# A change to a kernel

A Trainium2 kernel in Tile for eight cores. Each change is traced through the code before it is run; then its result is given, and at the end why.

## The reference

~~~python
import numpy as np
import jax
import jax.numpy as jnp
def _softmax(x, axis=-1):
    return jax.nn.softmax(x, axis=axis)
def _gelu(x):
    return jax.nn.gelu(x, approximate=True)
def _silu(x):
    return jax.nn.silu(x)
def _sigmoid(x):
    return jax.nn.sigmoid(x)
def _layernorm(x, axis=-1, eps=1e-05):
    m = jnp.mean(x, axis=axis, keepdims=True)
    v = jnp.var(x, axis=axis, keepdims=True)
    return (x - m) / jnp.sqrt(v + eps)
def _scatter_add(tgt, idx, src, axis=0):
    return tgt.at[idx].add(src)
def _segment_sum(src, seg, n):
    return jax.ops.segment_sum(src, seg, n)
kernel_name = 'mk_cond_resid_d2_seqx_r4_062244'
def setup_float32(seed: int=0):
    np.random.seed(seed)
    _w = jnp.asarray
    def _rec_inputs():
        import jax
        import jax.numpy as jnp
        _rk = jax.random.key(0)
        x = -0.000125 + 0.9999 * jax.random.normal(jax.random.fold_in(_rk, 1), (8, 512, 256), jnp.float32)
        _lenS = 512 - jax.random.randint(jax.random.fold_in(_rk, 7), (8,), 0, max(1, 512 // 4) + 1, jnp.int32)
        _lenS2 = 512 - jax.random.randint(jax.random.fold_in(_rk, 8), (8,), 0, max(1, 512 // 4) + 1, jnp.int32)
        cond_1024 = -0.00493535 + 1.00056 * jax.random.normal(jax.random.fold_in(_rk, 11), (8, 256), jnp.float32)
        return (x, cond_1024)
    x, cond_1024 = _rec_inputs()
    def _L0_cond_setup():
        import jax, jax.numpy as jnp
        import numpy as np
        import math
        D = 256
        H = 256
        key = jax.random.key(0)
        k1, k2, k3, k4 = jax.random.split(key, 4)
        x = jax.random.normal(k1, (64, 128, D), dtype=jnp.float32)
        h0 = jax.random.normal(k2, (64, H), dtype=jnp.float32)
        Wx = jax.random.normal(k3, (D, 4 * H), dtype=jnp.float32) / math.sqrt(D)
        Wh = jax.random.normal(k4, (H, 4 * H), dtype=jnp.float32) / math.sqrt(H)
        b = jnp.zeros((4 * H,), dtype=jnp.float32)
        return {'x': x, 'h0': h0, 'Wx': Wx, 'Wh': Wh, 'b': b}
    _L0_cond_all = _L0_cond_setup()
    _L0_cond_in = {k: v for k, v in _L0_cond_all.items() if k in ('Wx', 'Wh', 'b')}
    del _L0_cond_all
    def _L1_cond_setup():
        import jax, jax.numpy as jnp
        import numpy as np
        INPUT_DIM = 256
        LATENT_DIM = 256
        key = jax.random.key(0)
        ks = jax.random.split(key, 8)
        B, T = (64, 128)
        concat_dim = INPUT_DIM + LATENT_DIM
        s = lambda fan_in: 1.0 / np.sqrt(fan_in)
        return {'x': jax.random.normal(ks[0], (B, T, INPUT_DIM), dtype=jnp.float32), 'h0': jax.random.normal(ks[1], (B, LATENT_DIM), dtype=jnp.float32), 'w_W': jax.random.uniform(ks[2], (concat_dim, 2 * LATENT_DIM), jnp.float32, -s(concat_dim), s(concat_dim)), 'w_b': jax.random.uniform(ks[3], (2 * LATENT_DIM,), jnp.float32, -s(concat_dim), s(concat_dim)), 'wx_W': jax.random.uniform(ks[4], (INPUT_DIM, LATENT_DIM), jnp.float32, -s(INPUT_DIM), s(INPUT_DIM)), 'wx_b': jax.random.uniform(ks[5], (LATENT_DIM,), jnp.float32, -s(INPUT_DIM), s(INPUT_DIM)), 'wh_W': jax.random.uniform(ks[6], (LATENT_DIM, LATENT_DIM), jnp.float32, -s(LATENT_DIM), s(LATENT_DIM)), 'wh_b': jax.random.uniform(ks[7], (LATENT_DIM,), jnp.float32, -s(LATENT_DIM), s(LATENT_DIM))}
    _L1_cond_all = _L1_cond_setup()
    _L1_cond_in = {k: v for k, v in _L1_cond_all.items() if k in ('w_W', 'w_b', 'wx_W', 'wx_b', 'wh_W', 'wh_b')}
    del _L1_cond_all
    return {'x': x, 'cond_1024': cond_1024, 'L0_cond_Wx': _L0_cond_in['Wx'], 'L0_cond_Wh': _L0_cond_in['Wh'], 'L0_cond_b': _L0_cond_in['b'], 'L1_cond_w_W': _L1_cond_in['w_W'], 'L1_cond_w_b': _L1_cond_in['w_b'], 'L1_cond_wx_W': _L1_cond_in['wx_W'], 'L1_cond_wx_b': _L1_cond_in['wx_b'], 'L1_cond_wh_W': _L1_cond_in['wh_W'], 'L1_cond_wh_b': _L1_cond_in['wh_b']}
def reference_float32(x, cond_1024, L0_cond_Wx, L0_cond_Wh, L0_cond_b, L1_cond_w_W, L1_cond_w_b, L1_cond_wx_W, L1_cond_wx_b, L1_cond_wh_W, L1_cond_wh_b):
    import jax
    import jax.numpy as jnp
    def _L0_cond_ref(x, h0, Wx, Wh, b):
        import jax, jax.numpy as jnp
        import numpy as np
        import math
        D = 256
        H = 256
        Hdim = h0.shape[1]
        xW = jnp.einsum('ntd,dk->ntk', x, Wx) + b
        c0 = jnp.zeros_like(h0)
        def step(carry, xw_t):
            prev_h, prev_c = carry
            a = xw_t + prev_h @ Wh
            i = jax.nn.sigmoid(a[:, :Hdim])
            f = jax.nn.sigmoid(a[:, Hdim:2 * Hdim])
            o = jax.nn.sigmoid(a[:, 2 * Hdim:3 * Hdim])
            g = jnp.tanh(a[:, 3 * Hdim:])
            next_c = f * prev_c + i * g
            next_h = o * jnp.tanh(next_c)
            return ((next_h, next_c), next_h)
        xW_t = jnp.swapaxes(xW, 0, 1)
        _, hs = jax.lax.scan(step, (h0, c0), xW_t)
        hn = jnp.swapaxes(hs, 0, 1)
        return hn
    def _L1_cond_ref(x, h0, w_W, w_b, wx_W, wx_b, wh_W, wh_b):
        import jax, jax.numpy as jnp
        import numpy as np
        INPUT_DIM = 256
        LATENT_DIM = 256
        xT = jnp.swapaxes(x, 0, 1)
        def step(h, x_t):
            fused = jax.nn.sigmoid(jnp.concatenate([x_t, h], axis=-1) @ w_W + w_b)
            hidden_state, output_state = jnp.split(fused, 2, axis=-1)
            memory_state = x_t @ wx_W + wx_b + hidden_state * (h @ wh_W + wh_b)
            h_new = output_state * h + (1.0 - output_state) * jnp.tanh(memory_state)
            return (h_new, h_new)
        _, hs = jax.lax.scan(step, h0, xT)
        return jnp.swapaxes(hs, 0, 1)
    x = x + _L0_cond_ref(x, cond_1024, L0_cond_Wx, L0_cond_Wh, L0_cond_b)
    x = x + _L1_cond_ref(x, cond_1024, L1_cond_w_W, L1_cond_w_b, L1_cond_wx_W, L1_cond_wx_b, L1_cond_wh_W, L1_cond_wh_b)
    return x
_drawn_inputs = setup_float32
def setup_float32(seed=0):
    import zlib
    import numpy as np
    out = dict(_drawn_inputs(seed))
    spreads = {'L0_cond_b': (0.0, 0.1)}
    factors = {'L1_cond_w_b': 8.0, 'L1_cond_wh_b': 3.902}
    for name, (base, spread) in spreads.items():
        noise = np.random.default_rng([zlib.crc32(name.encode()), seed]).standard_normal(out[name].shape)
        drawn = base * np.exp(spread * noise) if base else spread * noise
        out[name] = jnp.asarray(drawn.astype(out[name].dtype))
    for name, factor in factors.items():
        out[name] = (out[name] * factor).astype(out[name].dtype)
    return out
def setup_inputs():
    return {k: jnp.asarray(v).astype(jnp.bfloat16) for k, v in setup_float32(0).items()}
def reference(**inputs):
    out = reference_float32(**{k: v.astype(jnp.float32) for k, v in inputs.items()})
    return jax.tree.map(lambda v: v.astype(jnp.bfloat16), out)
~~~

## The kernel

This version passes the check below. Lines that stand in the diff are not repeated here, as marked.

~~~python
# ... lines 1 to 5 stand in the diff
I32 = mybir.dt.int32
ACT = mybir.ActivationFunctionType
ALU = mybir.AluOpType
AX = mybir.AxisListType
ET = mybir.EngineType
T, D = 512, 256
# ... lines 12 to 17 stand in the diff
    return {
        "x": (("core_a", "core_b", "hbm"), None, None),
        "cond_1024": (("core_a", "core_b", "hbm"), None),
    }
def kernel(tc, ins, outs):
    nc = tc.nc
    out = outs[0]
    x, cond = ins["x"], ins["cond_1024"]
    with ExitStack() as es:
        pool = es.enter_context(tc.sbuf_pool(name="const", bufs=1))
        sb = es.enter_context(tc.sbuf_pool(name="work", bufs=3))
        ps = es.enter_context(tc.psum_pool(name="ps", bufs=1))
        xt = pool.tile([128, 4, D], BF, name="xt")
        wx0 = pool.tile([128, 2, 1024], BF, name="wx0")
        wh0 = pool.tile([128, 2, 1024], BF, name="wh0")
# ... lines 33 to 80 stand in the diff
            tps = []
            for k in range(2):
                tp = ps.tile([128, 4, 128], BF, name=f"tp{k}", tag="gi"[k])
                for j in range(4):
                    nc.tensor.transpose(tp[:, j], xt[:, j, k * 128:(k + 1) * 128], idt[:])
                tps.append(tp)
            for hs in range(2):
# ... lines 88 to 141 stand in the diff
                    b[gname] = ps.tile([128, 2, N], F32, name=f"p{gname}", tag=gname)
                    m = GATE[gname]
                    inject(b[gname][:], xW[:, s, m:m + 2, :])
# ... lines 145 to 217 stand in the diff
                    if gru:
# ... lines 219 to 313 stand in the diff
~~~

## The check

Each version is built for the chip and then run in the instruction-level simulator with its race detector on. The run must end, and the outputs must be finite and agree with the reference within bounds. A version can fail by a data race, a semaphore race, a deadlock, NaN or inf, wrong values, a read of memory that it has not written, or a refusal by the build. The simulator fills memory that was never written with NaN and refuses most reads of bytes that still belong to an earlier tile. Tile gives a tile its slot at its first write; tiles of one tag take their slots in the order in which the code first writes them, while other ready work may be reordered; a deadlock over slots is found when the kernel is built.

## Change 1, to the kernel above

~~~diff
--- before.py
+++ after.py
@@ -1,5 +1,5 @@
 from contextlib import ExitStack
-from concourse import mybir
+from concourse import bass, mybir
 from concourse.masks import make_identity
 BF = mybir.dt.bfloat16
 F32 = mybir.dt.float32
@@ -12,6 +12,7 @@
 L = 8
 N = T // L
 SWEEPS = 3
+G0 = 3
 TOL = 2.0 ** -8
 GROUPS = [list(range(8))]
 def input_shard_spec():
@@ -33,48 +34,54 @@
         w1 = pool.tile([128, 4, 512], BF, name="w1")
         wx1 = pool.tile([128, 2, 256], BF, name="wx1")
         wh1 = pool.tile([128, 2, 256], BF, name="wh1")
-        rowsA = pool.tile([10, 128], BF, name="rowsA")
+        rowsA = pool.tile([8, 128], BF, name="rowsA")
         rowsB = pool.tile([8, 128], BF, name="rowsB")
+        rowsC = pool.tile([2, 128], BF, name="rowsC")
         idt = pool.tile([128, 128], BF, name="idt")
         make_identity(nc, idt[:])
         warm = pool.tile([128, 1], F32, name="warm")
         zeros = pool.tile([128, 128], BF, name="zeros")
         nc.vector.memset(zeros[:], 0.0)
         nc.vector.memset(warm[:], 0.0)
-        nc.scalar.activation(warm[:], warm[:], ACT.Sigmoid)
-        row = lambda n: ins[n].rearrange("(m p) -> m p", p=128)
+        row = lambda a: a.rearrange("(m p) -> m p", p=128)
         WX = ins["L0_cond_Wx"].rearrange("(k p) m -> p k m", p=128)
-        with tc.manual_schedule(engines={ET.SP}):
+        with tc.manual_schedule(engines={ET.SP, ET.Activation}):
+            nc.scalar.dma_start(out=rowsA[:], in_=row(ins["L0_cond_b"]))
+            nc.scalar.activation(warm[:], warm[:], ACT.Sigmoid)
             nc.sync.dma_start(out=xt[:], in_=x[0].rearrange("(p j) d -> p j d", j=4))
-            nc.sync.dma_start(out=rowsA[0:8, :], in_=row("L0_cond_b"))
+            nc.sync.dma_start(out=wx0[:, :, 512:], in_=WX[:, :, 512:])
             nc.sync.dma_start(out=wx0[:, :, 0:512], in_=WX[:, :, 0:512])
-            nc.sync.dma_start(out=rowsA[8:10, :], in_=cond[0].rearrange("(m p) -> m p", p=128))
-            nc.sync.dma_start(out=wx0[:, :, 512:], in_=WX[:, :, 512:])
             nc.sync.dma_start(out=wh0[:], in_=ins["L0_cond_Wh"].rearrange("(k p) m -> p k m", p=128))
-            nc.sync.dma_start(out=rowsB[0:4, :], in_=row("L1_cond_w_b"))
-            nc.sync.dma_start(out=rowsB[4:6, :], in_=row("L1_cond_wx_b"))
-            nc.sync.dma_start(out=rowsB[6:8, :], in_=row("L1_cond_wh_b"))
+            nc.sync.dma_start(out=rowsC[:], in_=row(cond[0]))
+            nc.sync.dma_start(out=rowsB[0:2, :], in_=row(ins["L1_cond_w_b"])[0:2])
+            nc.sync.dma_start(out=rowsB[2:4, :], in_=row(ins["L1_cond_wh_b"]))
+            nc.sync.dma_start(out=rowsB[4:6, :], in_=row(ins["L1_cond_wx_b"]))
+            nc.sync.dma_start(out=rowsB[6:8, :], in_=row(ins["L1_cond_w_b"])[2:4])
             nc.sync.dma_start(out=w1[:], in_=ins["L1_cond_w_W"].rearrange("(k p) m -> p k m", p=128))
             nc.sync.dma_start(out=wx1[:], in_=ins["L1_cond_wx_W"].rearrange("(k p) m -> p k m", p=128))
             nc.sync.dma_start(out=wh1[:], in_=ins["L1_cond_wh_W"].rearrange("(k p) m -> p k m", p=128))
-        ones = pool.tile([128, 1], F32, name="ones")
+        ones = pool.tile([128, 1], BF, name="ones")
         nc.gpsimd.memset(ones[:], 1.0)
         xT = pool.tile([128, 2, L, N], BF, name="xT")
         xW = pool.tile([128, L, 8, N], BF, name="xW")
-        bA = pool.tile([128, 10], F32, name="bA")
-        bB = pool.tile([128, 8], F32, name="bB")
-        GB = pool.tile([128, 8, N], BF, name="GB")
-        HB = [pool.tile([128, 2, N + 2], BF, name=f"HB{p}") for p in range(SWEEPS + 1)]
-        GH = [pool.tile([128, 2, N + 2], BF, name=f"GH{p}") for p in range(SWEEPS + 1)]
-        CB = [pool.tile([128, 2, N + 2], BF, name=f"CB{p}") for p in range(SWEEPS + 1)]
+        ind = pool.tile([8, 8, 128], BF, name="ind")
+        HB, GH, CB = ([None] + [pool.tile([128, 2, N + 2], BF, name=f"{n}{p}") for p in range(1, SWEEPS + 1)]
+                      for n in ("HB", "GH", "CB"))
         START, END = slice(1, N + 1), slice(2, N + 2)
-        Y = [pool.tile([128, D], BF, name=f"Y{q}") for q in range(4)]
-        every = [pool.tile([128, 8, D], BF, name=f"every{q}") for q in range(4)]
+        Y = [pool.tile([N, D], BF, name=f"Y{s}") for s in range(L)]
+        every = [pool.tile([N, 8, D], BF, name=f"every{s}") for s in range(L)]
+        mx = pool.tile([1, 1], F32, name="mx")
+        mxs = pool.tile([1, 8], F32, name="mxs")
+        sl = lambda m: slice(m * 128, (m + 1) * 128)
+        GATE = {"g": 6, "i": 0, "f": 2, "o": 4}
+        def mm(dst, w, rhs):
+            nc.tensor.matmul(dst, w, rhs, start=False, stop=True, skip_group_check=True)
+        def inject(dst, src, w=None):
+            nc.tensor.matmul(dst, idt[:] if w is None else w, src, start=True, stop=False, skip_group_check=True)
         with tc.manual_schedule(engines={ET.PE, ET.Activation, ET.DVE}):
-            for t in (HB[0], GH[0], CB[0]):
-                nc.vector.memset(t[:, :, 2:], 0.0)
-            for p in range(SWEEPS + 1):
-                nc.vector.memset(CB[p][:, :, 1:2], 0.0)
+            nc.vector.tensor_copy(ind[:], idt[0:8, 0:8].unsqueeze(2).to_broadcast([8, 8, 128]))
+            for p in range(1, SWEEPS + 1):
+                nc.gpsimd.memset(CB[p][:, :, 1:2], 0.0)
             wt = ps.tile([128, 128], F32, name="wt", tag="o")
             for i in range(24):
                 nc.tensor.matmul(wt[:], zeros[:], zeros[:], start=True, stop=True)
@@ -88,54 +95,23 @@
                 for k in range(2):
                     eng = nc.vector.tensor_copy if k == 0 else nc.scalar.copy
                     eng(xT[:, k, hs * 4:hs * 4 + 4, :], tps[k][:].rearrange("p j (c h) -> p h j c", h=2)[:, hs])
-            bt = ps.tile([128, 10], BF, name="bt", tag="f")
-            nc.tensor.transpose(bt[:], rowsA[:], idt[:10, :10])
-            nc.vector.tensor_copy(bA[:], bt[:])
-            for p in range(SWEEPS + 1):
-                nc.gpsimd.tensor_copy(HB[p][:, :, 1:2], bA[:, 8:10].unsqueeze(2))
-                nc.gpsimd.tensor_copy(GH[p][:, :, 1:2], bA[:, 8:10].unsqueeze(2))
-            def x_part(quarter, half, tag, eng):
-                pt = ps.tile([128, 4, 2, N], F32, name="pt", tag=tag)
+            blocks = {}
+            def x_part(quarter, half, tag):
+                pt = blocks[quarter, half] = ps.tile([128, 4, 2, N], F32, name="pt", tag=tag)
+                inject(pt[:], ind[:, 4 * half:4 * half + 4, :], rowsA[:])
                 st = slice(2 * quarter, 2 * quarter + 2)
-                for j in range(4):
-                    m = 4 * half + j
+                for j in (2, 3, 0, 1) if half else range(4):
                     for k in range(2):
-                        nc.tensor.matmul(pt[:, j], wx0[:, k, m * 128:(m + 1) * 128], xT[:, k, st, :],
-                                         start=(k == 0), stop=(k == 1))
-                dst = xW[:, st, 4 * half:4 * half + 4, :]
-                if eng == "v":
-                    nc.vector.tensor_tensor(
-                        dst.rearrange("p s m c -> p m s c").rearrange("p m s c -> p m s c"), pt[:],
-                        bA[:, 4 * half:4 * half + 4].unsqueeze(2).unsqueeze(3).to_broadcast([128, 4, 2, N]), ALU.add)
-                else:
-                    for j in range(4):
-                        m = 4 * half + j
-                        nc.scalar.activation(xW[:, st, m, :], pt[:, j], ACT.Identity, bias=bA[:, m:m + 1])
-            x_part(0, 0, "R", "v")
-            x_part(1, 0, "QP", "s")
-            x_part(0, 1, "z", "v")
-            x_part(1, 1, "t", "v")
-            def gru_bias():
-                bt2 = ps.tile([128, 8], BF, name="bt2", tag="t")
-                nc.tensor.transpose(bt2[:], rowsB[:], idt[:8, :8])
-                nc.vector.tensor_copy(bB[:], bt2[:])
-                for m, col in enumerate((0, 1, 6, 7, 4, 5, 2, 3)):
-                    nc.gpsimd.tensor_copy(GB[:, m], bB[:, col:col + 1].to_broadcast([128, N]))
-            def later(tick):
-                if tick == 0:
-                    gru_bias()
-                    x_part(2, 0, "R", "v")
-                    x_part(2, 1, "QP", "v")
-                elif tick == 1:
-                    x_part(3, 0, "t", "v")
-                elif tick == 2:
-                    x_part(3, 1, "t", "v")
-            def mm(dst, w, rhs):
-                nc.tensor.matmul(dst, w, rhs, start=False, stop=True, skip_group_check=True)
-            def inject(dst, src):
-                nc.tensor.matmul(dst, idt[:], src, start=True, stop=False, skip_group_check=True)
-            sl = lambda m: slice(m * 128, (m + 1) * 128)
-            GATE = {"g": 6, "i": 0, "f": 2, "o": 4}
+                        mm(pt[:, j], wx0[:, k, sl(4 * half + j)], xT[:, k, st, :])
+            def evac(eng, quarter, half, e=slice(0, 2)):
+                dst = xW[:, 2 * quarter + e.start:2 * quarter + e.stop, 4 * half:4 * half + 4, :].rearrange("p s m c -> p m s c")
+                (nc.vector.tensor_copy if eng == "v" else nc.scalar.copy)(dst, blocks[quarter, half][:, :, e, :])
+            def given():
+                ct = ps.tile([128, 2], BF, name="ct", tag="R")
+                nc.tensor.transpose(ct[:], rowsC[:], idt[:2, :2])
+                nc.vector.tensor_copy(HB[1][:, :, 1:2], ct[:].unsqueeze(2))
+                for B in (HB[2], HB[3], GH[1], GH[2], GH[3]):
+                    nc.gpsimd.tensor_copy(B[:, :, 1:2], HB[1][:, :, 1:2])
             def inject_lstm(s):
                 b = {}
                 for gname in "gifo":
@@ -145,73 +121,129 @@
                 return b
             def inject_r():
                 R = ps.tile([128, 2, N], F32, name="R", tag="R")
-                inject(R[:], GB[:, 0:2])
+                inject(R[:], ind[:, 0:2, 0:N], rowsB[:])
                 return R
-            def run(steps, emit_y, extra=None):
-                n = len(steps)
-                banks = inject_lstm(steps[0][0])
-                x2 = pend = R = None
-                for tick in range(n + 1):
-                    lstm, gru = tick < n, tick > 0
+            tile = lambda name: sb.tile([128, 2, N], BF, name=name)
+            steps = []
+            st = (None, None, None)
+            for p in range(SWEEPS):
+                if p > 0:
+                    st = tuple(B[p][:, :, START] for B in (HB, CB, GH))
+                for s in range(L):
+                    if s == L - 1:
+                        new = tuple(B[p + 1][:, :, END] for B in (HB, CB, GH))
+                    else:
+                        new = tuple(tile(n)[:] for n in ("hn", "cn", "gn"))
+                    if p == 0 and s < G0:
+                        new = (new[0], new[1], None)
+                    steps.append((s, st, new, p == SWEEPS - 1, p > 0 or s >= G0))
+                    st = new
+            cnt = [None]
+            def gap(d, *srcs):
+                for i, B in srcs:
+                    dd = sb.tile([128, 2, N - 1], BF, name="dd")
+                    d2 = sb.tile([128, 2, N - 1], BF, name="d2")
+                    nc.vector.tensor_tensor(dd[:], B[SWEEPS - 1][:, :, 2:N + 1], B[SWEEPS][:, :, 2:N + 1], ALU.subtract)
+                    nc.vector.tensor_tensor(d2[:], dd[:], dd[:], ALU.mult)
+                    for k in range(2):
+                        nc.tensor.matmul(d[:, i], ones[:], d2[:, k], start=(k == 0), stop=(k == 1), skip_group_check=True)
+            def send(cc, s, tp, copy):
+                copy(Y[s][:], tp[:])
+                inc = cc.remote_dma_broadcast_einops(every[s][:], Y[s][:], remote_sem=cc.sems[s], repeat="R p d -> S p R d")
+                cc.wait_inc(cc.sems[s], inc, acquire=[every[s][:]])
+                nc.sync.dma_start(out=out.rearrange("r (c s) d -> s c r d", s=L)[s], in_=every[s][:])
+            x_part(0, 1, "QP")
+            x_part(0, 0, "R")
+            x_part(1, 0, "z")
+            x_part(1, 1, "t")
+            nt = len(steps)
+            with tc.collective(replica_groups=GROUPS, shared_outs=[e[:] for e in every] + [mxs[:]], sems=L + 1) as cc:
+                banks = x2 = pend = R = None
+                for tick in range(nt + 1):
+                    lstm = tick < nt
+                    gru = tick > 0 and steps[tick - 1][4]
+                    last = not lstm
                     if lstm:
-                        s, (h, c), (hn, cn), _, _, _ = steps[tick]
-                        for gname in "gifo":
-                            for m in range(2):
-                                for k in range(2):
-                                    mm(banks[gname][:, m], wh0[:, k, sl(GATE[gname] + m)], h[:, k])
+                        s, (h, c, _), (hn, cn, _), _, _ = steps[tick]
+                        if h is None:
+                            bank = lambda n: blocks[0, GATE[n] // 4][:, GATE[n] % 4:GATE[n] % 4 + 2, 0, :]
+                            names = "gio"
+                        else:
+                            bank = lambda n: banks[n][:]
+                            names = "gifo"
+                            for n in names:
+                                for m in range(2):
+                                    for k in range(2):
+                                        mm(banks[n][:, m], wh0[:, k, sl(GATE[n] + m)], h[:, k])
                         gt = {}
-                        for gname in "gifo":
-                            gt[gname] = sb.tile([128, 2, N], BF, name=f"s{gname}")
-                            nc.scalar.activation(gt[gname][:], banks[gname][:], ACT.Tanh if gname == "g" else ACT.Sigmoid)
+                        for n in names:
+                            gt[n] = tile(f"s{n}")
+                            nc.scalar.activation(gt[n][:], bank(n), ACT.Tanh if n == "g" else ACT.Sigmoid)
                     if pend is not None:
                         pend()
                         pend = None
+                    if tick == 0:
+                        evac("v", 0, 1, slice(1, 2))
                     if lstm:
-                        t1 = sb.tile([128, 2, N], BF, name="t1")
-                        t2 = sb.tile([128, 2, N], BF, name="t2")
-                        nc.vector.tensor_tensor(t1[:], gt["i"][:], gt["g"][:], ALU.mult)
-                        nc.vector.tensor_tensor(t2[:], gt["f"][:], c, ALU.mult)
-                        nc.vector.tensor_tensor(cn, t1[:], t2[:], ALU.add)
+                        if c is None:
+                            nc.vector.tensor_tensor(cn, gt["i"][:], gt["g"][:], ALU.mult)
+                        else:
+                            t1, t2 = tile("t1"), tile("t2")
+                            nc.vector.tensor_tensor(t1[:], gt["i"][:], gt["g"][:], ALU.mult)
+                            nc.vector.tensor_tensor(t2[:], gt["f"][:], c, ALU.mult)
+                            nc.vector.tensor_tensor(cn, t1[:], t2[:], ALU.add)
+                    if tick == 0:
+                        evac("v", 0, 0, slice(1, 2))
+                    elif tick == 1:
+                        evac("v", 0, 0, slice(0, 1))
+                    elif tick == 3:
+                        given()
                     if gru:
-                        s1, _, _, g, gn, y = steps[tick - 1]
+                        s1, (_, _, g), (_, _, gn), emit, _ = steps[tick - 1]
                         if R is None:
                             R = inject_r()
                         for m in range(2):
                             for k in range(2):
                                 mm(R[:, m], w1[:, k, sl(m)], x2[:, k])
                         QP = ps.tile([128, 4, N], F32, name="QP", tag="QP")
-                        inject(QP[:], GB[:, 2:6])
+                        inject(QP[:], ind[:, 2:6, 0:N], rowsB[:])
                         for m in range(2):
                             for k in range(2):
                                 mm(QP[:, 2 + m], wx1[:, k, sl(m)], x2[:, k])
                         Z = ps.tile([128, 2, N], F32, name="Z", tag="z")
-                        inject(Z[:], GB[:, 6:8])
-                        for m in range(2):
-                            for k in range(2):
-                                mm(R[:, m], w1[:, 2 + k, sl(m)], g[:, k])
-                        for m in range(2):
-                            for k in range(2):
-                                mm(QP[:, m], wh1[:, k, sl(m)], g[:, k])
+                        inject(Z[:], ind[:, 6:8, 0:N], rowsB[:])
+                        if g is not None:
+                            for m in range(2):
+                                for k in range(2):
+                                    mm(R[:, m], w1[:, 2 + k, sl(m)], g[:, k])
+                            for m in range(2):
+                                for k in range(2):
+                                    mm(QP[:, m], wh1[:, k, sl(m)], g[:, k])
                         for m in range(2):
                             for k in range(2):
                                 mm(Z[:, m], w1[:, k, sl(2 + m)], x2[:, k])
-                        for m in range(2):
-                            for k in range(2):
-                                mm(Z[:, m], w1[:, 2 + k, sl(2 + m)], g[:, k])
-                        rr = sb.tile([128, 2, N], BF, name="rr")
+                        if g is not None:
+                            for m in range(2):
+                                for k in range(2):
+                                    mm(Z[:, m], w1[:, 2 + k, sl(2 + m)], g[:, k])
+                        rr = tile("rr")
                         nc.scalar.activation(rr[:], R[:], ACT.Sigmoid)
                         R = None
-                    if extra is not None:
-                        extra(tick)
+                    if last:
+                        cnt[0] = ps.tile([1, 3, N - 1], F32, name="cnt", tag="g")
+                        yt = ps.tile([N, 2, 128], F32, name="yt", tag="t")
+                        for k in range(2):
+                            nc.tensor.matmul(yt[:, k], x2[:, k], idt[:], start=True, stop=False, skip_group_check=True)
+                        gap(cnt[0], (0, HB))
                     if lstm:
-                        th = sb.tile([128, 2, N], BF, name="th")
+                        th = tile("th")
                         nc.scalar.activation(th[:], cn, ACT.Tanh)
                     if gru:
-                        z = sb.tile([128, 2, N], BF, name="z")
+                        z = tile("z")
                         nc.scalar.activation(z[:], Z[:], ACT.Sigmoid)
-                        rq = sb.tile([128, 2, N], BF, name="rq")
+                        rq = tile("rq")
                         nc.vector.tensor_tensor(rq[:], rr[:], QP[:, 0:2], ALU.mult)
-                    if tick + 1 < n:
+                    if tick + 1 < nt:
                         banks = inject_lstm(steps[tick + 1][0])
                     if lstm and gru:
                         R = inject_r()
@@ -219,95 +251,128 @@
                         mm(QP[:, 2:4], idt[:], rq[:])
                     if lstm:
                         nc.vector.tensor_tensor(hn, gt["o"][:], th[:], ALU.mult)
-                        x2n = sb.tile([128, 2, N], BF, name="x2")
-                        nc.vector.tensor_tensor(x2n[:], xT[:, :, s, :], hn, ALU.add)
+                        if tick + 1 <= nt and steps[tick][4]:
+                            x2n = tile("x2")
+                            nc.vector.tensor_tensor(x2n[:], xT[:, :, s, :], hn, ALU.add)
+                    if tick == 0:
+                        evac("s", 1, 0)
+                        evac("v", 1, 1)
+                        evac("v", 0, 1, slice(0, 1))
+                    elif tick == 1:
+                        x_part(2, 1, "QP")
+                        x_part(2, 0, "R")
+                        evac("s", 2, 1)
+                        evac("v", 2, 0)
+                    elif tick == 2:
+                        x_part(3, 0, "z")
+                        x_part(3, 1, "t")
+                        evac("s", 3, 0)
+                        evac("v", 3, 1)
                     if gru:
-                        tm = sb.tile([128, 2, N], BF, name="tm")
+                        tm = tile("tm")
                         nc.scalar.activation(tm[:], QP[:, 2:4], ACT.Tanh)
-                        u = sb.tile([128, 2, N], BF, name="u")
+                        u = tile("u")
                         nc.vector.tensor_scalar(u[:], z[:], -1.0, 1.0, ALU.mult, ALU.add)
-                        zh = sb.tile([128, 2, N], BF, name="zh")
-                        nc.vector.tensor_tensor(zh[:], z[:], g, ALU.mult)
-                        def pend(u=u, tm=tm, zh=zh, gn=gn, y=y, x2=x2, s1=s1):
-                            ut = sb.tile([128, 2, N], BF, name="ut")
+                        zh = None
+                        if g is not None:
+                            zh = tile("zh")
+                            nc.vector.tensor_tensor(zh[:], z[:], g, ALU.mult)
+                        if last:
+                            for k in range(2):
+                                nc.tensor.matmul(yt[:, k], zh[:, k], idt[:], start=False, stop=False, skip_group_check=True)
+                            gap(cnt[0], (1, CB))
+                        def pend(u=u, tm=tm, zh=zh, gn=gn, x2=x2, s1=s1, emit=emit, last=last):
+                            if zh is None:
+                                nc.vector.tensor_tensor(gn, u[:], tm[:], ALU.mult)
+                                return
+                            ut = tile("ut")
                             nc.vector.tensor_tensor(ut[:], u[:], tm[:], ALU.mult)
+                            if last:
+                                for k in range(2):
+                                    mm(yt[:, k], ut[:, k], idt[:])
                             nc.vector.tensor_tensor(gn, zh[:], ut[:], ALU.add)
-                            if y is not None:
-                                eng = nc.vector if s1 == L - 1 else nc.gpsimd
-                                eng.tensor_tensor(y[:, :, s1 % 2, :], x2[:], gn, ALU.add)
-                    if lstm:
+                            if emit and not last:
+                                y = tile("y")
+                                nc.gpsimd.tensor_tensor(y[:], x2[:], gn, ALU.add)
+                                ys[s1] = y
+                    if tick > 1 and steps[tick - 2][3]:
+                        s2 = steps[tick - 2][0]
+                        tp = ps.tile([N, D], BF, name="tpo", tag="t" if lstm else "f")
+                        for k in range(2):
+                            nc.tensor.transpose(tp[:, k * 128:(k + 1) * 128], ys[s2][:, k], idt[:])
+                        send(cc, s2, tp, nc.scalar.copy)
+                    if tick == 0:
+                        ys = {}
+                    if lstm and steps[tick][4]:
                         x2 = x2n
-                    if emit_y is not None and tick > 1:
-                        s2, *_, y2 = steps[tick - 2]
-                        if y2 is not None and s2 % 2 == 1:
-                            emit_y(s2 // 2, y2)
                 pend()
-                if emit_y is not None:
-                    emit_y(steps[-1][0] // 2, steps[-1][-1])
-            def sweep_steps(p, final):
-                h, c, g = HB[p][:, :, START], CB[p][:, :, START], GH[p][:, :, START]
-                res = []
-                for s in range(L):
-                    if s == L - 1:
-                        hn, cn, gn = (B[p + 1][:, :, END] for B in (HB, CB, GH))
-                    else:
-                        hn = sb.tile([128, 2, N], BF, name="hn")[:]
-                        cn = sb.tile([128, 2, N], BF, name="cn")[:]
-                        gn = sb.tile([128, 2, N], BF, name="gn")[:]
-                    if final and s % 2 == 0:
-                        y = sb.tile([128, 2, 2, N], BF, name="y")
-                    res.append((s, (h, c), (hn, cn), g, gn, y if final else None))
-                    h, c, g = hn, cn, gn
-                return res
-            def to_rows(q, y):
-                tp = ps.tile([128, D], BF, name="tpo", tag="t")
-                for k in range(2):
-                    nc.tensor.transpose(tp[:, k * 128:(k + 1) * 128], y[:, k], idt[:])
-                nc.scalar.copy(Y[q][:], tp[:])
-            def store(q):
-                for e in range(2):
-                    nc.sync.dma_start(
-                        out=out.rearrange("r (c q e) d -> q e c r d", q=4, e=2)[q, e],
-                        in_=every[q][e * 64:(e + 1) * 64])
-            with tc.collective(replica_groups=GROUPS, shared_outs=[e[:] for e in every], sems=4) as cc:
-                def send(q, y):
-                    to_rows(q, y)
-                    inc = cc.remote_dma_broadcast_einops(every[q][:], Y[q][:], remote_sem=cc.sems[q], repeat="R p d -> S p R d")
-                    cc.wait_inc(cc.sems[q], inc, acquire=[every[q][:]])
-                    store(q)
-                steps = []
-                for p in range(SWEEPS):
-                    steps += sweep_steps(p, p == SWEEPS - 1)
-                run(steps, send, later)
-            cnt = ps.tile([1, 6, N - 1], F32, name="cnt", tag="QP")
-            for i, B in enumerate((HB, CB, GH)):
-                d = sb.tile([128, 2, N - 1], F32, name="d")
-                d2 = sb.tile([128, 2, N - 1], F32, name="d2")
-                a, b = (B[p][:, :, 2:N + 1] for p in (SWEEPS - 1, SWEEPS))
-                nc.vector.tensor_tensor(d[:], a, b, ALU.subtract)
-                nc.vector.tensor_tensor(d2[:], d[:], d[:], ALU.mult)
-                for k in range(2):
-                    nc.tensor.matmul(cnt[:, 2 * i:2 * i + 1], ones[:], d2[:, k], start=(k == 0), stop=(k == 1), skip_group_check=True)
-            okm = pool.tile([1, 3, N - 1], F32, name="okm")
-            nc.vector.tensor_scalar(okm[:], cnt[:].rearrange("o (a b) c -> o a b c", b=2)[:, :, 0], D * TOL ** 2, None, ALU.is_le)
-            ok = pool.tile([1, 1], F32, name="ok")
-            nc.vector.tensor_reduce(ok[:], okm[:], AX.XY, ALU.min)
-            oks = pool.tile([1, 8], F32, name="oks")
-            with tc.collective(replica_groups=GROUPS, shared_outs=[oks[:]], sems=1) as cc:
-                inc = cc.remote_dma_broadcast_einops(oks[:], ok[:], remote_sem=cc.sems[0], repeat="R p f -> S p (R f)")
-                cc.wait_inc(cc.sems[0], inc, acquire=[oks[:]])
-            okall = pool.tile([1, 1], F32, name="okall")
-            nc.vector.tensor_reduce(okall[:], oks[:], AX.X, ALU.min)
-            oki = pool.tile([1, 1], I32, name="oki")
-            nc.vector.tensor_copy(oki[:], okall[:])
-            v = nc.values_load(oki[0:1, 0:1], min_val=0, max_val=1)
-            with tc.If(v == 0, preferred_fallthrough_block=False):
-                with tc.For_i(0, N - 1, 1):
-                    for B in (HB, CB, GH):
-                        nc.vector.tensor_copy(B[SWEEPS - 1][:, :, 2:], B[SWEEPS][:, :, 2:])
-                    run(sweep_steps(SWEEPS - 1, True), to_rows)
-                with tc.collective(replica_groups=GROUPS, shared_outs=[e[:] for e in every], sems=4) as cc:
-                    for q in range(4):
-                        inc = cc.remote_dma_broadcast_einops(every[q][:], Y[q][:], remote_sem=cc.sems[q], repeat="R p d -> S p R d")
-                        cc.wait_inc(cc.sems[q], inc, acquire=[every[q][:]])
-                        store(q)
+                send(cc, L - 1, yt[:].rearrange("c k d -> c (k d)"), lambda o, i: nc.scalar.copy(o, i))
+                gap(cnt[0], (2, GH))
+                nc.vector.tensor_reduce(mx[:], cnt[0][:], AX.XY, ALU.max)
+                inc = cc.remote_dma_broadcast_einops(mxs[:], mx[:], remote_sem=cc.sems[L], repeat="R p f -> S p (R f)")
+                cc.wait_inc(cc.sems[L], inc, acquire=[mxs[:]])
+            top = pool.tile([1, 1], F32, name="top")
+            nc.vector.tensor_reduce(top[:], mxs[:], AX.X, ALU.max)
+            bad = pool.tile([1, 1], I32, name="bad")
+            nc.vector.tensor_scalar(bad[:], top[:], D * TOL ** 2, None, ALU.is_gt)
+            v = nc.values_load(bad[0:1, 0:1], min_val=0, max_val=1)
+            with tc.If(v != 0, preferred_fallthrough_block=False):
+                xo = pool.tile([128, 2, T], BF, name="xo")
+                wo = pool.tile([128, 8, T], BF, name="wo")
+                yo = pool.tile([128, 2, T], BF, name="yo")
+                nc.vector.tensor_copy(xo[:].rearrange("p k (c s) -> p k s c", s=L), xT[:])
+                for m in range(8):
+                    nc.vector.tensor_copy(wo[:, m].rearrange("p (c s) -> p s c", s=L), xW[:, :, m])
+                one = lambda name, n=2: pool.tile([128, n, 1], BF, name=name)
+                h, c, g = one("h1"), one("c1"), one("g1")
+                nc.vector.tensor_copy(h[:], HB[1][:, :, 1:2])
+                nc.vector.tensor_copy(g[:], HB[1][:, :, 1:2])
+                nc.vector.memset(c[:], 0.0)
+                xi, wi, gs, gg, t1, t2, th, x2, fu, rq, tm, dl, yi = (
+                    one(f"o{i}", n) for i, n in enumerate((2, 8, 6, 2, 2, 2, 2, 2, 4, 2, 2, 2, 2)))
+                with tc.For_i(0, T, 1) as i:
+                    nc.vector.tensor_copy(xi[:], xo[:, :, bass.ds(i, 1)])
+                    nc.vector.tensor_copy(wi[:], wo[:, :, bass.ds(i, 1)])
+                    A = ps.tile([128, 8, 1], F32, name="A", tag="i")
+                    inject(A[:], wi[:])
+                    for m in range(8):
+                        for k in range(2):
+                            mm(A[:, m], wh0[:, k, sl(m)], h[:, k])
+                    nc.scalar.activation(gs[:], A[:, 0:6], ACT.Sigmoid)
+                    nc.scalar.activation(gg[:], A[:, 6:8], ACT.Tanh)
+                    nc.vector.tensor_tensor(t1[:], gs[:, 0:2], gg[:], ALU.mult)
+                    nc.vector.tensor_tensor(t2[:], gs[:, 2:4], c[:], ALU.mult)
+                    nc.vector.tensor_tensor(c[:], t1[:], t2[:], ALU.add)
+                    nc.scalar.activation(th[:], c[:], ACT.Tanh)
+                    nc.vector.tensor_tensor(h[:], gs[:, 4:6], th[:], ALU.mult)
+                    nc.vector.tensor_tensor(x2[:], xi[:], h[:], ALU.add)
+                    G = ps.tile([128, 8, 1], F32, name="G", tag="R")
+                    inject(G[:], ind[:, :, 0:1], rowsB[:])
+                    for m in range(2):
+                        for k in range(2):
+                            mm(G[:, 2 + m], wh1[:, k, sl(m)], g[:, k])
+                            mm(G[:, 4 + m], wx1[:, k, sl(m)], x2[:, k])
+                            for col, wm in ((m, m), (6 + m, 2 + m)):
+                                mm(G[:, col], w1[:, k, sl(wm)], x2[:, k])
+                                mm(G[:, col], w1[:, 2 + k, sl(wm)], g[:, k])
+                    nc.scalar.activation(fu[:, 0:2], G[:, 0:2], ACT.Sigmoid)
+                    nc.scalar.activation(fu[:, 2:4], G[:, 6:8], ACT.Sigmoid)
+                    nc.vector.tensor_tensor(rq[:], fu[:, 0:2], G[:, 2:4], ALU.mult)
+                    mm(G[:, 4:6], idt[:], rq[:])
+                    nc.scalar.activation(tm[:], G[:, 4:6], ACT.Tanh)
+                    nc.vector.tensor_tensor(dl[:], g[:], tm[:], ALU.subtract)
+                    nc.vector.tensor_tensor(dl[:], dl[:], fu[:, 2:4], ALU.mult)
+                    nc.vector.tensor_tensor(g[:], tm[:], dl[:], ALU.add)
+                    nc.vector.tensor_tensor(yi[:], x2[:], g[:], ALU.add)
+                    nc.vector.tensor_copy(yo[:, :, bass.ds(i, 1)], yi[:])
+                again = [pool.tile([128, 8, D], BF, name=f"again{j}") for j in range(4)]
+                for j in range(4):
+                    tp = ps.tile([128, D], BF, name="tp2", tag="t")
+                    for k in range(2):
+                        nc.tensor.transpose(tp[:, k * 128:(k + 1) * 128], yo[:, k, j * 128:(j + 1) * 128], idt[:])
+                    nc.scalar.copy(xt[:, j], tp[:])
+                with tc.collective(replica_groups=GROUPS, shared_outs=[a[:] for a in again], sems=4) as cc:
+                    for j in range(4):
+                        inc = cc.remote_dma_broadcast_einops(again[j][:], xt[:, j], remote_sem=cc.sems[j], repeat="R p d -> S p R d")
+                        cc.wait_inc(cc.sems[j], inc, acquire=[again[j][:]])
+                        nc.sync.dma_start(out=out.rearrange("r (j p) d -> j p r d", j=4)[j], in_=again[j][:])
~~~

### Trace

1. Hunks in diff order.
 - Imports gain `bass`; `G0 = 3` is new.
 - Load block: `rowsA` shrinks to 8 rows, `rowsC` holds cond, and `rowsB` is reordered to w_b[0:2], wh_b, wx_b, w_b[2:4]. ACT also issues one DMA.
 - `ones` becomes BF; `ind` [8,8,128] replaces bA, bB and GB. `HB`, `GH` and `CB` lose index 0. `Y` and `every` become eight 64-partition tiles.
 - `x_part` injects its bias by matmul and leaves blocks in tags QP, R, z and t; `evac` copies them into `xW`; `given` uses tag R.
 - `run` becomes one 25-tick loop (nt = 24). The first step has no state, and the GRU joins at s = 3 of sweep 0.
 - The last tick builds `yt` (tag t) by accumulation and `cnt` (tag g).
 - One collective with nine semaphores carries outputs and `mxs`.
 - The fallback is now a sequential loop of 512 trips.

2. Are the bias matmuls right? `inject(pt[:], ind[:, 4 * half:4 * half + 4, :], rowsA[:])` has K = 8, stationary [8,128] and moving 4*128 = 512 columns. `ind[k,m,c]` is 1 only where k = m, so column block m receives row m of the bias. `pt` is 4*2*64*4 = 2048 bytes, exactly one bank, and this single `start=True` covers it. All later `mm` calls use `start=False`, so they add.
 For the GRU, R takes rows 0:2 (reset), QP takes 2:6 (wh_b, then wx_b), and Z takes 6:8. These match the loads into `rowsB`.

3. Does `xW` exist before each inject? Tick 0 reads s = 0 straight from the blocks: g is half 1, j 2:4; i is half 0, j 0:2; o is half 1, j 0:2.
 The inject for tick 1 reads `xW[:, 1]`. The `evac("v", 0, 1, slice(1, 2))` and `evac("v", 0, 0, slice(1, 2))` calls of tick 0 write it beforehand. Quarter 1 is copied at the end of tick 0, ahead of tick 1's inject of s = 2. Quarter 2 is copied in tick 1, and s = 4 is injected in tick 3. Quarter 3 is copied in tick 2, and s = 6 is injected in tick 5. `xW[:, 0]` is complete in tick 1 and first needed in tick 7.

4. Can the one-slot tags deadlock? QP's block (0,1) has its last read at the end of tick 0, and the next QP tile comes in tick 1. R's block (0,0) is last read by the evac early in tick 1, before `x_part(2, 0, "R")`. `given` takes R in tick 3, and the GRU's R comes in tick 4. Tags z and t are refilled in tick 2 after tick 0's copies. Every release precedes the next first write in code order, so no cycle appears.

5. Is the state written before use? For s = 0, 1, 2 of sweep 0, `gn` is None, and `steps[tick][4]` is False so no x2 is made. At tick 3 x2 is made; tick 4 runs the GRU with g None, omitting the h terms, and `pend` writes gn = u*tm. That is exact for zero state.
 At tick 8, h is `HB[1]` columns 1..64: column 1 comes from `given`, and 2..64 from tick 7's END write. `GH[1]` END is written by `pend` in tick 9 before tick 9's matmuls read it. `CB` column 1 is memset for p = 1..3. Column 0 is never read.

6. First trip of the emit path, tick 18: `pend` for step 16 writes `ys[0]`, then `tpo` [64,256] BF in tag t is transposed and sent. `out.rearrange("r (c s) d -> s c r d", s=L)[s]` maps time c*8+s, matching the chunk columns. At tick 24, step 22 uses tag f while `yt` holds t. Those rows agree.

7. Does `cnt` survive its three groups? Each `gap` opens [1,63] with `start=(k == 0)` and closes it with k = 1 before another group opens. A later start clears bits, not data, so the finished sums remain.

8. Does `yt` survive in the same way? It is [64, 2, 128] F32, 1024 bytes per partition, so both k halves lie in one bank and the same two quadrants. Tick 24 issues `nc.tensor.matmul(yt[:, k], x2[:, k], idt[:], start=True, stop=False, skip_group_check=True)` for k = 0 and then for k = 1.
 - k = 0: bits cleared, columns 0..127 hold x2 transposed, their bits set.
 - k = 1: `start=True` again. The Trainium skill's PSUM page states that such a matmul clears the bits of the whole 2 KiB bank over the quadrants it writes, leaving data. Columns 128..255 are then written and set; columns 0..127 keep their data with clear bits.
 - zh, k = 0, `start=False`: the bit is clear, so zh overwrites x2 and sets the bit. For k = 1 the bit is set, so zh adds.
 - `pend`: `mm(yt[:, k], ut[:, k], idt[:])` adds in both halves.
 Final `yt[:, 0]` = zh + ut and `yt[:, 1]` = x2 + zh + ut. Unlike step 7, the first group was still open when the second start came. The flag `skip_group_check=True` asks for the group check to be skipped, so no complaint is expected from it.

9. How far does this reach? `send(cc, L - 1, yt...)` stores it, so features 0..127 at times 7, 15, ..., 511 lack x2 = x + LSTM output, of order 1. That is a sixteenth of the output, finite, on every core and every schedule, since PE issue order is fixed and matmuls complete in order.

10. Could the fallback hide it? It overwrites `out` only if `top` exceeds `D * TOL ** 2`. The gap reads HB, CB and GH; `gn` comes from DVE as zh + ut, untouched by `yt`. So the fault cannot trigger the repair. Only a failure of the sweeps to settle would, with 8 steps of decay per sweep and an RMS threshold of 2^-8; the gates make settling likely, though this is not computed here.

11. Other places. `mx` is a DVE max from PSUM, written before its broadcast. `bad` is 0 or 1, matching `values_load`. The added SBUF tiles are small: `every` totals 32 KiB and `again` 16 KiB per partition. `ones` and `d2` are both BF for the PE. The ACT-issued `rowsA` DMA writes all eight rows its readers use.

12. Weighing: ordering, slots and first writes close. The one certain fault is the second `start=True` in `yt`'s bank, which drops x2 from half the features of the last step in each chunk. No error accompanies it, so the forecast is wrong values in the comparison. The remaining doubt is the fallback firing and rewriting the output.

Verdict before the run: it gives wrong values (chance of passing: 6 in 100).

### Result

The version gave wrong values.

~~~text
AssertionError: relative error 2.403086e-01 > 2e-2
assert 0.24030864903899954 < 0.02
~~~

## Trying a fix

Step 8 found this fault. The measured 0.2403 against the limit 0.02 fits step 9: x2 lost from one sixteenth of the output gives at most about sqrt(1/16) = 0.25. The repair must leave only the first `yt` matmul clearing the bank; no other printed group repeats the slip.

~~~diff
--- before.py
+++ after.py
@@ -234,5 +234,5 @@
                         yt = ps.tile([N, 2, 128], F32, name="yt", tag="t")
                         for k in range(2):
-                            nc.tensor.matmul(yt[:, k], x2[:, k], idt[:], start=True, stop=False, skip_group_check=True)
+                            nc.tensor.matmul(yt[:, k], x2[:, k], idt[:], start=(k == 0), stop=False, skip_group_check=True)
                         gap(cnt[0], (0, HB))
                     if lstm:
~~~

With `start=(k == 0)` the first matmul clears the bits of the whole bank. The k = 1 matmul finds its columns clear, overwrites them and leaves the bits of columns 0..127 set, so zh and ut add in both halves. Slots, shapes and instruction counts stay as they were. The remaining risk is a smaller numerical error hidden under 0.24. Chance of passing: 90 in 100.

The patched version passed the check.

The run confirms the cause and its one-line cure; the patched version was not run on a chip. The patch adds no order and gives up nothing of the change. "at most about" is not a bound: a sixteenth counts elements, the size of x2 is not computed, and the formula of the error is not printed. "must leave only the first" is too strong, since a separate bank for each half would also do.

## Why change 1 failed

The rule that decides the case is in the Trainium skill's PSUM page: an opening matmul clears the written-bits of the whole 2 KiB bank over the quadrants it writes, and keeps the data. Before the change, `y` was summed outside PSUM and `to_rows` only transposed it, so no sum was open in that bank when the second half was written. By the same page a chip is harmed, with wrong sums and no error raised.

The trace in hindsight. The forecast was right. Step 8 decided it, and step 9's sixteenth recounts as one s of eight times 128 of 256 features. Step 10 left open whether the fallback would rewrite `out`; a failing error near 0.25 indicates that it did not repair the result. Step 7's separation holds: each `cnt` sum closes with k = 1 before the next opens, and the patched version keeps those lines.

To carry over. When a change keeps several sums open in one PSUM bank, check whether a second `start=True` falls in the same bank and quadrants before an earlier slice has received its last matmul.
